# A change to a kernel

A Trainium2 kernel in Tile. Each change is traced through the code before it is run; then its result is given, and at the end why.

## The inputs

The reference program's inputs, by name, type and shape:

~~~text
L0_attn_x: float32 [4, 512, 256]
L0_attn_wq_codes: float32 [256, 2048]
L0_attn_wq_scales: float32 [8, 2048]
L0_attn_bq: float32 [2048]
L0_attn_wk_codes: float32 [256, 2048]
L0_attn_wk_scales: float32 [8, 2048]
L0_attn_bk: float32 [2048]
L0_attn_wv_codes: float32 [256, 2048]
L0_attn_wv_scales: float32 [8, 2048]
L0_attn_bv: float32 [2048]
L0_attn_wo_codes: float32 [2048, 256]
L0_attn_wo_scales: float32 [64, 256]
L0_attn_bo: float32 [256]
L0_ffn_router_w: float32 [64, 256]
L0_ffn_router_bias: float32 [64]
L0_ffn_gate_w: float32 [64, 64, 256]
L0_ffn_up_w: float32 [64, 64, 256]
L0_ffn_down_w: float32 [64, 256, 64]
L0_ffn_sh_gate_w: float32 [2, 256, 256]
L0_ffn_sh_up_w: float32 [2, 256, 256]
L0_ffn_sh_down_w: float32 [2, 256, 256]
~~~

## The kernel

This version passes the check below. Lines that stand in the diff are not repeated here, as marked.

~~~python
# ... lines 1 to 4 stand in the diff
from concourse.masks import make_identity
from concourse._compat import with_exitstack
F32 = mybir.dt.float32
FR = mybir.dt.float32r
BF = mybir.dt.bfloat16
U32 = mybir.dt.uint32
AF = mybir.ActivationFunctionType
ALU = mybir.AluOpType
AX = mybir.AxisListType
PSUM = bass.MemoryType.PSUM
DRAM = bass.MemoryType.DRAM
B, S, D = 4, 512, 256
H, HD = 16, 128
N = B * S
NT = N // 128
TB = S // 128
# ... lines 21 to 39 stand in the diff
        PE.matmul(o, lhsT=lh, rhs=rl, start=False, stop=False)
# ... lines 41 to 56 stand in the diff
    POOL.memset(mhalf, -0.5)
    ones = const.tile([128, 128], BF)
    POOL.memset(ones, 1.0)
    trif = const.tile([128, 128], F32)
    POOL.memset(trif, 1.0)
# ... lines 62 to 122 stand in the diff
                PE.matmul(lg3[:, i, :], lhsT=xf[:, c, i * 128:(i + 1) * 128], rhs=rw[:, c, :],
# ... lines 124 to 216 stand in the diff
        tk = pool.tile([128, G], F32, name="tk")
# ... lines 218 to 417 stand in the diff
    ins, args = {}, []
    for name, v in arrays.items():
        v = np.ascontiguousarray(v)
        ins[f"in_{name}"] = v
        args.append(nc.dram_tensor(f"in_{name}", v.shape, mybir.dt.from_np(v.dtype), kind="ExternalInput").ap())
    args.append(nc.dram_tensor("out_0", (B, S, D), F32, kind="ExternalOutput").ap())
    with tile.TileContext(nc) as tc:
        macaron_kernel(tc, *args)
    r = run_bass_kernel_spmd(nc, [ins], core_ids=[0])
    return r.results[0]["out_0"]
~~~

## The check

Each version is built for the chip and then run in the instruction-level simulator with its race detector on. The run must end, and the outputs must be finite and agree with the reference within bounds. A version can fail by a data race, a semaphore race, a deadlock, NaN or inf, wrong values, a read of memory that it has not written, or a refusal by the build. The simulator fills memory that was never written with NaN and refuses most reads of bytes that still belong to an earlier tile. Tile gives a tile its slot at its first write; tiles of one tag take their slots in the order in which the code first writes them, while other ready work may be reordered; a deadlock over slots is found when the kernel is built. The race detector takes semaphore waits and drains, with what follows from them, as order. Queue order serves between TensorE's matmuls and transposes, except in the row-tile case below; on another engine it does not order a compute instruction's write after an earlier compute instruction's read, whatever the distance. It also counts as data races, when nothing orders them, two engines on one PSUM bank and 32-partition quadrant, reads included; two matmuls from different row tiles of one tiling mode into one bank and quadrant; and two Pool instructions in which different Q7 cores both read or both write the same 16 partitions, the cores being counted from each operand's start partition. A wait on an engine's compute instruction covers its earlier compute instructions. Most reads of SBUF or PSUM bytes last written under another tensor's name are refused, padding included.

## Change 1, to the kernel above

~~~diff
--- before.py
+++ after.py
@@ -1,4 +1,5 @@
 from contextlib import ExitStack
+from itertools import cycle
 import concourse.bass as bass
 import concourse.tile as tile
 from concourse import mybir
@@ -21,19 +22,22 @@
 E, K, F, CAP = 64, 4, 64, 32
 G = E // 4
 NSLOT = E * CAP
+XW = D + 2 * E
 NEG = -3.0e38
 ISQ = 1.0 / (HD ** 0.5)
 EPS = 1e-5
+XB, HB, WB, PB, TBUF, SH2, WE1, WE2, NSA = 3, 1, 2, 5, 3, 2, 5, 8, 2
 @with_exitstack
-def macaron_kernel(ctx, tc, x_in, wc_in, ws_in, bqkv_in, rows_in, rw_in, gu_in, dn_in, sh_in, out):
+def macaron_kernel(ctx, tc, x_in, cqk_in, sqk_in, cvo_in, svo_in, bqkv_in, rows_in, rw_in, gu_in, dn_in, sh_in, out):
     nc = tc.nc
     PE, ACT, DVE, POOL = nc.tensor, nc.scalar, nc.vector, nc.gpsimd
     const = ctx.enter_context(tc.tile_pool(name="const", bufs=1))
     common = ctx.enter_context(tc.tile_pool(name="common", bufs=1))
     psum = ctx.enter_context(tc.tile_pool(name="psum", bufs=1, space=PSUM))
     dram = ctx.enter_context(tc.tile_pool(name="dram", bufs=1, space=DRAM))
-    def bank(tag, bufs):
-        t = psum.tile([128, 512], F32, name=tag, tag=tag, bufs=bufs)
+    NB = dict(pj=3, s=2, pt=2, av=1)
+    def bank(tag):
+        t = psum.tile([128, 512], F32, name=tag, tag=tag, bufs=NB[tag])
         return t
     def mm3(o, lh, ll, rh, rl, start, stop):
         PE.matmul(o, lhsT=lh, rhs=rh, start=start, stop=False)
@@ -41,16 +45,15 @@
         PE.matmul(o, lhsT=ll, rhs=rh, start=False, stop=stop)
     xs = const.tile([128, NT, D], F32)
     xv = x_in.rearrange("b (i p) d -> p (b i) d", p=128)
-    for b in range(B):
-        nc.sync.dma_start(xs[:, b * TB:(b + 1) * TB, :], xv[:, b * TB:(b + 1) * TB, :])
+    for t in range(TB):
+        (nc.sync if t % 2 == 0 else nc.scalar).dma_start(xs[:, t, :], xv[:, t, :])
     rw = const.tile([128, 2, E], F32)
-    nc.sync.dma_start(rw, rw_in)
+    nc.scalar.dma_start(rw, rw_in)
     rbias = const.tile([128, E], F32)
     nc.sync.dma_start(rbias, rows_in[0:1, 0:E].partition_broadcast(128))
-    obias = const.tile([128, D], F32)
-    nc.sync.dma_start(obias, rows_in[0:1, E:E + D].partition_broadcast(128))
     bqkv = const.tile([128, 3, H], F32)
     nc.sync.dma_start(bqkv, bqkv_in)
+    obias = const.tile([128, D], F32)
     ident = const.tile([128, 128], F32)
     make_identity(nc, ident)
     mhalf = const.tile([128, TB], F32)
@@ -62,61 +65,68 @@
     POOL.affine_select(out=trif, in_=trif, pattern=[[1, 128]], compare_op=ALU.is_gt, fill=0.0, base=0, channel_multiplier=-1)
     tri = const.tile([128, 128], BF)
     DVE.scalar_tensor_tensor(tri, ident, -64.0, trif, ALU.mult, ALU.add)
-    key0 = const.tile([128, TB, E], F32)
-    POOL.iota(key0, pattern=[[0, TB], [-CAP, E]], base=NSLOT - 64, channel_multiplier=0, allow_small_or_imprecise_dtypes=True)
-    ramp = const.tile([128, NT], F32)
-    POOL.iota(ramp, pattern=[[-128, NT]], base=N, channel_multiplier=-1, allow_small_or_imprecise_dtypes=True)
+    rampr = const.tile([E, S], F32)
+    POOL.iota(rampr, pattern=[[-1, S]], base=N, channel_multiplier=0, allow_small_or_imprecise_dtypes=True)
+    t4 = const.tile([128, NT], F32)
+    POOL.iota(t4, pattern=[[K * 128, NT]], base=0, channel_multiplier=K, allow_small_or_imprecise_dtypes=True)
+    before = const.tile([E, E], BF)
+    POOL.tensor_copy(before, trif[0:E, 0:E])
+    identb = const.tile([128, 128], BF)
+    POOL.tensor_copy(identb, ident)
     mask4 = const.tile([128, 4], F32)
-    POOL.memset(mask4, 0.5)
+    POOL.memset(mask4, 1.0)
     POOL.affine_select(out=mask4, in_=mask4, pattern=[[-32, 4]], compare_op=ALU.is_ge, fill=0.0, base=0, channel_multiplier=1)
     POOL.affine_select(out=mask4, in_=mask4, pattern=[[32, 4]], compare_op=ALU.is_ge, fill=0.0, base=31, channel_multiplier=-1)
-    zrow = const.tile([1, D + E], F32)
-    POOL.memset(zrow, 0.0)
+    zrow = const.tile([1, XW], F32)
+    POOL.memset(zrow[:, 0:D + E], 0.0)
+    POOL.memset(zrow[:, D + E:XW], float(N * K))
+    zero = const.tile([128, D], F32)
+    POOL.memset(zero, 0.0)
     shh = const.tile([128, 3072], FR)
     shl = const.tile([128, 3072], FR)
-    xw_d = [dram.tile([N + 1, D + E], F32, name=f"xw{f}") for f in range(2)]
-    y_d = [dram.tile([NSLOT + 1, D], F32, name=f"y{f}") for f in range(2)]
-    wq_d = dram.tile([8, 128, 2, 2048], F32)
-    for f in range(2):
-        nc.sync.dma_start(y_d[f][NSLOT:NSLOT + 1, :], zrow[:, 0:D])
-        nc.sync.dma_start(xw_d[f][N:N + 1, :], zrow)
-    rt = []
-    for f in range(2):
-        rt.append(dict(
-            slot=const.tile([128, NT, K], U32, name=f"slot{f}", tag="slot", bufs=2),
-            cnt=None,
-            top=None,
-        ))
-    def layernorm(b, tag):
+    xw_d = [dram.tile([N + 1, XW], F32, name=f"xw{f}") for f in range(2)]
+    z_d = [dram.tile([N * K, D], F32, name=f"z{f}") for f in range(2)]
+    wqk_d = dram.tile([H, 128, 1024], F32)
+    wvo_d = dram.tile([H // 2, 2, 128, 1024], F32)
+    rt = [dict(cnt=None, top=None) for f in range(2)]
+    nx = {}
+    def layernorm(b, key, ffn, tag="pj"):
         mv = common.tile([128, TB, 2], F32, name="mv", bufs=2)
+        rs = common.tile([128, TB], F32, name="rs", bufs=2)
+        rstd = common.tile([128, TB], F32, name="rstd", bufs=2)
         for i in range(TB):
             st = common.tile([128, 6], F32, name="st", bufs=2)
             DVE.bn_stats(st, xs[:, b * TB + i, :])
             DVE.bn_aggr(mv[:, i, :], st)
-        rs = common.tile([128, TB], F32, name="rs", bufs=2)
         DVE.tensor_scalar(rs, mv[:, :, 1], EPS, None, ALU.add)
-        rstd = common.tile([128, TB], F32, name="rstd", bufs=2)
         POOL.tensor_tensor(rstd, rs, mhalf, ALU.pow)
+        yield
         xn = common.tile([128, TB, D], F32, name="xn", bufs=1)
         for i in range(TB):
             DVE.tensor_scalar(xn[:, i, :], xs[:, b * TB + i, :], mv[:, i, 0:1], rstd[:, i:i + 1], ALU.subtract, ALU.mult)
-        xh = common.tile([128, 2, S], FR, name="xh", bufs=2)
-        xl = common.tile([128, 2, S], FR, name="xl", bufs=2)
-        xf = common.tile([128, 2, S], F32, name="xf", bufs=1) if tag == "ffn" else None
+        yield
+        xh = common.tile([128, 2, S], FR, name="xh", bufs=XB)
+        xl = common.tile([128, 2, S], FR, name="xl", bufs=XB)
+        xf = common.tile([128, 2, S], F32, name="xf", bufs=1) if ffn else None
         for c in range(2):
-            p = bank("pj", 2)
+            p = bank(tag)
             for i in range(TB):
                 PE.transpose(p[:, i * 128:(i + 1) * 128], xn[:, i, c * 128:(c + 1) * 128], ident)
-            if xf is not None:
+            if ffn:
                 ACT.copy(xf[:, c, :], p)
             ACT.copy(xh[:, c, :], p)
-            DVE.tensor_tensor(xl[:, c, :], p, xh[:, c, :].bitcast(F32), ALU.subtract)
-        return xn, xf, xh, xl
-    def routing(f, b, xn, xf):
+            if ffn:
+                POOL.tensor_tensor(xl[:, c, :], xf[:, c, :], xh[:, c, :].bitcast(F32), ALU.subtract)
+            else:
+                DVE.tensor_tensor(xl[:, c, :], p, xh[:, c, :].bitcast(F32), ALU.subtract)
+            yield
+        nx[key] = (xn, xf, xh, xl)
+    def routing(f, b, tag="pj"):
         R = rt[f]
+        xn, xf, _, _ = nx[f, b]
         nc.sync.dma_start(
             xw_d[f][b * S:(b + 1) * S, 0:D].rearrange("(i p) d -> p i d", p=128), xn)
-        lg = bank("pj", 2)
+        lg = bank(tag)
         lg3 = lg[:, 0:TB * E].rearrange("p (i e) -> p i e", e=E)
         for i in range(TB):
             for c in range(2):
@@ -124,93 +134,97 @@
                           start=c == 0, stop=c == 1)
         lb = common.tile([128, TB, E], F32, name="lb")
         DVE.tensor_tensor(lb, lg3, rbias[:, None, :].to_broadcast([128, TB, E]), ALU.add)
-        m8 = common.tile([128, TB, 8], F32, name="m8")
-        for i in range(TB):
-            DVE.max(m8[:, i, :], lb[:, i, :])
-        POOL.memset(m8[:, :, K:8], NEG)
-        mr = common.tile([128, TB, E], F32, name="mr")
-        for i in range(TB):
-            DVE.match_replace(mr[:, i, :], m8[:, i, :], lb[:, i, :], -3.3e38)
-        sel = common.tile([128, TB, E], BF, name="sel")
-        DVE.tensor_tensor(sel, lb, mr, ALU.not_equal)
         mx = common.tile([128, TB], F32, name="mx")
         DVE.tensor_reduce(mx, lg3, AX.X, ALU.max)
         ex = common.tile([128, TB, E], F32, name="ex")
         DVE.tensor_tensor(ex, lg3, mx[:, :, None].to_broadcast([128, TB, E]), ALU.subtract)
+        yield
+        m8 = common.tile([128, TB, 8], F32, name="m8")
+        for i in range(TB):
+            DVE.max(m8[:, i, :], lb[:, i, :])
+        POOL.memset(m8[:, :, K:8], NEG)
+        mr = common.tile([128, TB, E], F32, name="mr")
+        for i in range(TB):
+            DVE.match_replace(mr[:, i, :], m8[:, i, :], lb[:, i, :], -3.3e38)
+        sel = common.tile([128, TB, E], BF, name="sel")
+        DVE.tensor_tensor(sel, lb, mr, ALU.not_equal)
+        yield
+        tp = psum.tile([128, 1024], BF, name="selp", tag=tag, bufs=NB[tag])
+        for i in range(TB):
+            PE.transpose(tp[0:E, i * 128:(i + 1) * 128], sel[:, i, :], identb)
+        wk = common.tile([E, CAP + S], F32, name="wk")
+        if R["top"] is None:
+            POOL.memset(wk[:, 0:CAP], 0.0)
+        else:
+            DVE.tensor_copy(wk[:, 0:CAP], R["top"])
+        DVE.scalar_tensor_tensor(wk[:, CAP:CAP + S], rampr, float(-b * S), tp[0:E, 0:S], ALU.add, ALU.mult)
+        selt = common.tile([E, S], BF, name="selt")
+        ACT.copy(selt, tp[0:E, 0:S])
+        top = common.tile([E, CAP], F32, name="top", bufs=2)
+        for r in range(CAP // 8):
+            DVE.max(top[:, 8 * r:8 * r + 8], wk)
+            if r < CAP // 8 - 1:
+                DVE.match_replace(wk, top[:, 8 * r:8 * r + 8], wk, -1.0)
+        R["top"] = top
+        yield
+        wd = common.tile([128, TB, 2, E], F32, name="wd")
         ACT.activation(ex, ex, AF.Exp)
         DVE.tensor_tensor(ex, ex, sel, ALU.mult)
         sm = common.tile([128, TB], F32, name="sm")
         DVE.tensor_reduce(sm, ex, AX.X, ALU.add)
         rsm = common.tile([128, TB], F32, name="rsm")
         DVE.reciprocal(rsm, sm)
-        DVE.tensor_tensor(ex, ex, rsm[:, :, None].to_broadcast([128, TB, E]), ALU.mult)
+        DVE.scalar_tensor_tensor(wd[:, :, 0, :], ex, 0.5, rsm[:, :, None].to_broadcast([128, TB, E]), ALU.mult, ALU.mult)
+        kp = bank(tag)
+        kp3 = kp[:, 0:TB * E].rearrange("p (i e) -> p i e", e=E)
+        for i in range(TB):
+            PE.matmul(kp3[:, i, :], lhsT=selt[:, i * 128:(i + 1) * 128], rhs=before, start=True, stop=True)
+        DVE.tensor_tensor(wd[:, :, 1, :], kp3, t4[:, b * TB:(b + 1) * TB, None].to_broadcast([128, TB, E]), ALU.add)
         nc.sync.dma_start(
-            xw_d[f][b * S:(b + 1) * S, D:D + E].rearrange("(i p) e -> p i e", p=128), ex)
-        pre = common.tile([128, TB, E], BF, name="pre")
-        if R["cnt"] is None:
-            POOL.memset(pre[:, 0, :], 0.0)
-        else:
-            DVE.tensor_copy(pre[:, 0, :], R["cnt"])
-        for i in range(1, TB):
-            DVE.tensor_tensor(pre[:, i, :], pre[:, i - 1, :], sel[:, i - 1, :], ALU.add)
-        cnt = common.tile([128, E], BF, name="cnt", bufs=2)
-        DVE.tensor_tensor(cnt, pre[:, TB - 1, :], sel[:, TB - 1, :], ALU.add)
-        R["cnt"] = cnt
-        rk = bank("pj", 2)
-        rk3 = rk[:, 0:TB * E].rearrange("p (i e) -> p i e", e=E)
-        PE.matmul(rk[:, 0:TB * E], lhsT=tri, rhs=sel.rearrange("p i e -> p (i e)"), start=True, stop=False)
-        PE.matmul(rk[:, 0:TB * E], lhsT=ones, rhs=pre.rearrange("p i e -> p (i e)"), start=False, stop=True)
-        ky = common.tile([128, TB, E], F32, name="ky")
-        DVE.tensor_tensor(ky, key0, rk3, ALU.subtract)
-        DVE.scalar_tensor_tensor(ky, rk3, -32.5, ky, ALU.is_lt, ALU.mult)
-        k8 = common.tile([128, TB, 8], F32, name="k8")
-        for i in range(TB):
-            DVE.max(k8[:, i, :], ky[:, i, :])
-        DVE.tensor_scalar(R["slot"][:, b * TB:(b + 1) * TB, :], k8[:, :, 0:K], -1.0, float(NSLOT), ALU.mult, ALU.add)
-        kt = common.tile([128, TB, E], F32, name="kt")
-        DVE.tensor_tensor(kt, sel, ramp[:, b * TB:(b + 1) * TB, None].to_broadcast([128, TB, E]), ALU.mult)
-        tp = bank("pj", 2)
-        for i in range(TB):
-            PE.transpose(tp[0:E, i * 128:(i + 1) * 128], kt[:, i, :], ident)
-        wk = common.tile([E, CAP + S], F32, name="wk")
-        if R["top"] is None:
-            POOL.memset(wk[:, 0:CAP], 0.0)
-        else:
-            DVE.tensor_copy(wk[:, 0:CAP], R["top"])
-        ACT.copy(wk[:, CAP:CAP + S], tp[0:E, :])
-        top = common.tile([E, CAP], F32, name="top", bufs=2)
-        for r in range(CAP // 8):
-            DVE.max(top[:, 8 * r:8 * r + 8], wk)
-            if r < CAP // 8 - 1:
-                DVE.match_replace(wk, top[:, 8 * r:8 * r + 8], wk, -1.0)
-        R["top"] = top
-    def shared_ffn(b, xh, xl):
-        hh = common.tile([128, 4, S], FR, name="hh")
-        hl = common.tile([128, 4, S], FR, name="hl")
-        for fc in range(4):
-            gp = bank("s", 2)
-            up = bank("pt", 2)
-            for o, base in ((gp, 0), (up, 1024)):
-                for c in range(2):
-                    sl = slice(base + c * 512 + fc * 128, base + c * 512 + fc * 128 + 128)
-                    mm3(o, shh[:, sl], shl[:, sl], xh[:, c, :], xl[:, c, :], c == 0, c == 1)
-            sg = common.tile([128, S], F32, name="sg", bufs=2)
-            ACT.activation(sg, gp, AF.Silu)
-            hf = common.tile([128, S], F32, name="hf", bufs=2)
-            DVE.tensor_tensor(hf, sg, up, ALU.mult)
-            ACT.copy(hh[:, fc, :], hf)
-            DVE.tensor_tensor(hl[:, fc, :], hf, hh[:, fc, :].bitcast(F32), ALU.subtract)
-        for i in range(TB):
-            op = bank("o", 1)
+            xw_d[f][b * S:(b + 1) * S, D:XW].rearrange("(i p) e -> p i e", p=128),
+            wd.rearrange("p i u e -> p i (u e)"))
+        yield
+    HS = S // 2
+    def shared_ffn(f, b, tags=("pj",)):
+        _, _, xh, xl = nx[f, b]
+        tg = cycle(tags)
+        for half in range(2):
+            ts_ = slice(half * HS, half * HS + HS)
+            hh = common.tile([128, 4, HS], FR, name="hh", bufs=HB)
+            hl = common.tile([128, 4, HS], FR, name="hl", bufs=HB)
             for fc in range(4):
-                sl = slice(i * 128, (i + 1) * 128)
-                ws = slice(2048 + fc * 256, 2048 + fc * 256 + 256)
-                mm3(op[:, 0:D], hh[:, fc, sl], hl[:, fc, sl], shh[:, ws], shl[:, ws], fc == 0, fc == 3)
-            xt = xs[:, b * TB + i, :]
-            DVE.scalar_tensor_tensor(xt, op[:, 0:D], 0.5, xt, ALU.mult, ALU.add)
-    def experts(f, pool):
+                gp = bank(next(tg))
+                for base in (0, 1):
+                    o = gp[:, base * HS:base * HS + HS]
+                    for c in range(2):
+                        sl = slice(base * 1024 + c * 512 + fc * 128, base * 1024 + c * 512 + fc * 128 + 128)
+                        mm3(o, shh[:, sl], shl[:, sl], xh[:, c, ts_], xl[:, c, ts_], c == 0, c == 1)
+                sg = common.tile([128, HS], F32, name="sg", bufs=2)
+                ACT.activation(sg, gp[:, 0:HS], AF.Silu)
+                hf = common.tile([128, HS], F32, name="hf", bufs=2)
+                DVE.tensor_tensor(hf, sg, gp[:, HS:2 * HS], ALU.mult)
+                ACT.copy(hh[:, fc, :], hf)
+                POOL.tensor_tensor(hl[:, fc, :], hf, hh[:, fc, :].bitcast(F32), ALU.subtract)
+                yield
+            op = bank(next(tg))
+            for i in range(2):
+                for fc in range(4):
+                    sl = slice(i * 128, (i + 1) * 128)
+                    ws = slice(2048 + fc * 256, 2048 + fc * 256 + 256)
+                    mm3(op[:, i * D:i * D + D], hh[:, fc, sl], hl[:, fc, sl], shh[:, ws], shl[:, ws], fc == 0, fc == 3)
+            t0 = b * TB + half * 2
+            xt = xs[:, t0:t0 + 2, :]
+            DVE.scalar_tensor_tensor(xt, op.rearrange("p (i d) -> p i d", i=2), 0.5, xt, ALU.mult, ALU.add)
+            yield
+    def clear(f):
+        for q in range(4):
+            nc.sync.dma_start(
+                z_d[f][q * N:(q + 1) * N, :].rearrange("(p r) d -> p r d", p=128),
+                zero[:, None, :].to_broadcast([128, N // 128, D]))
+            yield
+    def experts(f, pool, wbufs):
         R = rt[f]
-        tp = bank("pj", 2)
+        tp = bank("pt")
         PE.transpose(tp[0:CAP, 0:E], R["top"], ident[0:E, 0:E])
         tki = pool.tile([128, G], U32, name="tki")
         tv = tp[0:CAP, 0:E].rearrange("c (g j) -> c j g", j=4)
@@ -218,200 +232,386 @@
         for j in range(4):
             DVE.tensor_scalar(tk[32 * j:32 * j + 32, :], tv[:, j, :], 0.0, -1.0, ALU.max, ALU.mult)
         DVE.tensor_scalar(tki, tk, float(N), None, ALU.add)
-        for g in range(G):
-            wgu = pool.tile([128, 2, 4, 2 * F], F32, name="wgu", bufs=3)
+        scat = []
+        T = {}
+        yield
+        def take(g):
+            wgu = pool.tile([128, 2, 4, 2 * F], F32, name="wgu", bufs=wbufs)
             nc.sync.dma_start(wgu, gu_in[g])
-            wdn = pool.tile([64, 4, D], F32, name="wdn", bufs=3)
-            nc.sync.dma_start(wdn, dn_in[g])
-            xg = pool.tile([128, D + E], F32, name="xg", bufs=4)
+            if g % 2 == 0:
+                wdn = pool.tile([128, 4, D], F32, name="wdn", bufs=(wbufs + 1) // 2)
+                nc.sync.dma_start(wdn, dn_in[g // 2])
+                T["dn"] = wdn
+            wdn = T["dn"]
+            xg = pool.tile([128, XW], F32, name="xg", bufs=5)
             POOL.indirect_dma_start(out=xg, out_offset=None, in_=xw_d[f],
                                     in_offset=bass.IndirectOffsetOnAxis(ap=tki[:, g:g + 1], axis=0))
-            ws4 = pool.tile([128, 4], F32, name="ws4", bufs=2)
-            DVE.tensor_tensor(ws4, xg[:, D + 4 * g:D + 4 * g + 4], mask4, ALU.mult)
-            wsl = pool.tile([128, 1], F32, name="wsl", bufs=4)
-            DVE.tensor_reduce(wsl, ws4, AX.X, ALU.add)
-            tp = bank("pj", 2)
+            T[g] = [wgu, wdn, xg]
+        def turn(g):
+            xg = T[g][2]
+            tp = bank("pt")
             for c in range(2):
                 PE.transpose(tp[:, c * 128:(c + 1) * 128], xg[:, c * 128:(c + 1) * 128], ident)
-            xgt = pool.tile([128, 2, 128], F32, name="xgt", bufs=2)
+            xgt = pool.tile([128, 2, 128], F32, name="xgt", bufs=3)
             ACT.copy(xgt.rearrange("p c s -> p (c s)"), tp[:, 0:256])
-            gu = bank("s", 2)
+            wp = pool.tile([128, 2, 4], F32, name="wp", bufs=2)
+            xv_ = xg[:, D:XW].rearrange("p (u e) -> p u e", u=2)[:, :, 4 * g:4 * g + 4]
+            DVE.tensor_tensor(wp, xv_, mask4[:, None, :].to_broadcast([128, 2, 4]), ALU.mult)
+            wsl = pool.tile([128, 2], F32, name="wsl", bufs=5)
+            DVE.tensor_reduce(wsl, wp, AX.X, ALU.add)
+            dst = pool.tile([128, 1], U32, name="dst", bufs=5)
+            DVE.tensor_copy(dst, wsl[:, 1:2])
+            T[g] += [xgt, wsl, dst]
+        def widen(g):
+            wgu, _, _, xgt = T[g][:4]
+            gu = bank("s")
             for c in range(2):
                 for j in range(4):
                     PE.matmul(gu[32 * j:32 * j + 32, 0:2 * F], lhsT=xgt[:, c, 32 * j:32 * j + 32],
                               rhs=wgu[:, c, j, :], start=c == 0, stop=c == 1)
             sg = pool.tile([128, F], F32, name="esg", bufs=2)
             ACT.activation(sg, gu[:, 0:F], AF.Silu)
-            h = pool.tile([128, F], F32, name="eh", bufs=2)
-            DVE.tensor_tensor(h, sg, gu[:, F:2 * F], ALU.mult)
-            hp = bank("av", 1)
-            PE.transpose(hp[0:64, 0:128], h, ident)
-            ht = pool.tile([64, 128], F32, name="eht", bufs=2)
-            ACT.copy(ht, hp[0:64, 0:128])
-            yp = bank("pt", 2)
+            if g % 2 == 0:
+                T["h"] = pool.tile([128, 2, F], F32, name="eh", bufs=2)
+            DVE.tensor_tensor(T["h"][:, g % 2, :], sg, gu[:, F:2 * F], ALU.mult)
+        def narrow(g):
+            _, wdn, _, _, wsl, dst = T.pop(g)
+            hb = slice(64 * (g % 2), 64 * (g % 2) + 64)
+            if g % 2 == 0:
+                hp = bank("av")
+                PE.transpose(hp[:, 0:128], T["h"].rearrange("p u f -> p (u f)"), ident)
+                ht = pool.tile([128, 128], F32, name="eht", bufs=2)
+                ACT.copy(ht, hp[:, 0:128])
+                T["ht"] = ht
+            ht = T["ht"]
+            yp = bank("pt")
             for j in range(4):
-                PE.matmul(yp[32 * j:32 * j + 32, 0:D], lhsT=ht[:, 32 * j:32 * j + 32], rhs=wdn[:, j, :],
+                PE.matmul(yp[32 * j:32 * j + 32, 0:D], lhsT=ht[hb, 32 * j:32 * j + 32], rhs=wdn[hb, j, :],
                           start=True, stop=True)
-            ys = pool.tile([128, D], F32, name="ys", bufs=3)
-            DVE.tensor_scalar(ys, yp[:, 0:D], wsl, None, ALU.mult)
-            nc.sync.dma_start(y_d[f][g * 128:(g + 1) * 128, :], ys)
-    def combine(f, b, pool, store):
-        R = rt[f]
+            ys = pool.tile([128, D], F32, name="ys", bufs=4)
+            DVE.tensor_scalar(ys, yp[:, 0:D], wsl[:, 0:1], None, ALU.mult)
+            ins = POOL.indirect_dma_start(out=z_d[f], out_offset=bass.IndirectOffsetOnAxis(ap=dst, axis=0),
+                                          in_=ys, in_offset=None, bounds_check=N * K - 1, oob_is_err=False).ins
+            for p in scat:
+                tc.declare_no_dep(ins, p, reason="every result has a row of its own")
+            scat.append(ins)
+        for g in range(G + 5):
+            for lag, fn in ((0, take), (2, turn), (3, widen), (5, narrow)):
+                if 0 <= g - lag < G:
+                    fn(g - lag)
+            yield
+    def combine(f, b, pool, tag, bufs, store):
         for i in range(TB):
             t = b * TB + i
-            gy = pool.tile([128, K, D], F32, name="gy", bufs=3)
+            gz = pool.tile([128, K, D], F32, name="gz", tag=tag, bufs=bufs)
+            nc.sync.dma_start(gz, z_d[f][t * 128 * K:(t + 1) * 128 * K, :].rearrange("(p k) d -> p k d", k=K))
             for k in range(K):
-                POOL.indirect_dma_start(out=gy[:, k, :], out_offset=None, in_=y_d[f],
-                                        in_offset=bass.IndirectOffsetOnAxis(ap=R["slot"][:, t, k:k + 1], axis=0))
-            for k in range(K):
-                DVE.tensor_tensor(xs[:, t, :], xs[:, t, :], gy[:, k, :], ALU.add)
+                DVE.tensor_tensor(xs[:, t, :], xs[:, t, :], gz[:, k, :], ALU.add)
             if store:
                 nc.sync.dma_start(out[b, i * 128:(i + 1) * 128, :], xs[:, t, :])
-    with ExitStack() as c1:
-        p1 = c1.enter_context(tc.tile_pool(name="ffn1", bufs=1))
-        pw = c1.enter_context(tc.tile_pool(name="prep", bufs=1))
-        shf = pw.tile([128, 3072], F32, name="shf")
-        nc.sync.dma_start(shf, sh_in)
-        ACT.copy(shh, shf)
-        DVE.tensor_tensor(shl, shf, shh.bitcast(F32), ALU.subtract)
-        for b in range(B):
-            xn, xf, xh, xl = layernorm(b, "ffn")
-            routing(0, b, xn, xf)
-            shared_ffn(b, xh, xl)
-        experts(0, p1)
-        bvb = pw.tile([128, H, 128], F32, name="bvb")
-        DVE.tensor_copy(bvb, bqkv[:, 2, :, None].to_broadcast([128, H, 128]))
-        bp = bank("o", 1)
-        for pr in range(8):
-            wc = pw.tile([128, 2048], F32, name="wc")
-            nc.scalar.dma_start(wc, wc_in[pr])
-            ws = pw.tile([128, 2048], F32, name="wsc")
-            for q in range(4):
-                nc.scalar.dma_start(ws[32 * q:32 * q + 32, :], ws_in[pr, q:q + 1, :].partition_broadcast(32))
-            POOL.tensor_tensor(wc, wc, ws, ALU.mult)
-            hl = pw.tile([128, 2, 2048], FR, name="whl")
-            ACT.copy(hl[:, 0, :], wc)
-            DVE.tensor_tensor(hl[:, 1, :], wc, hl[:, 0, :].bitcast(F32), ALU.subtract)
-            nc.scalar.dma_start(wq_d[pr], hl.bitcast(F32))
-            for h in range(2):
-                PE.matmul(bp[:, 0:D], lhsT=bvb[:, 2 * pr + h, :], rhs=wc[:, 1536 + h * 256:1536 + h * 256 + 256],
-                          start=pr == 0 and h == 0, stop=pr == 7 and h == 1)
+            yield
+    st_ = {}
+    def product(codes, scales, factor=None):
+        wc = common.tile([128, 512], F32, name="wc", bufs=2)
+        nc.sync.dma_start(wc, codes)
+        ws = common.tile([128, 512], F32, name="wsc", bufs=2)
+        for q in range(4):
+            nc.sync.dma_start(ws[32 * q:32 * q + 32, :], scales[q:q + 1, :].partition_broadcast(32))
+        if factor is not None:
+            POOL.tensor_scalar(ws[:, 0:256], ws[:, 0:256], factor, None, ALU.mult)
+        POOL.tensor_tensor(wc, wc, ws, ALU.mult)
+        return wc
+    def split(w, hi, lo):
+        ACT.copy(hi, w)
+        POOL.tensor_tensor(lo, w, hi.bitcast(F32), ALU.subtract)
+    def head_weights(b, h):
+        wqk = common.tile([128, 2, 2, 256], FR, name="wqk", bufs=2)
+        flat = wqk.rearrange("p m u f -> p (m u f)").bitcast(F32)
+        if b == 0:
+            wc = product(cqk_in[h], sqk_in[h], ISQ)
+            split(wc.rearrange("p (m f) -> p m f", m=2), wqk[:, :, 0, :], wqk[:, :, 1, :])
+            nc.sync.dma_start(wqk_d[h], flat)
+        else:
+            nc.sync.dma_start(flat, wqk_d[h])
+        st_[b, h, "w"] = wqk
+        st_[b, h, "qk"] = [None, None]
+    def pair_weights(b, pr):
+        t = []
+        for m, name in ((0, "wv"), (1, "wo")):
+            w = common.tile([128, 2, 2, 256], FR, name=name, bufs=2)
+            flat = w.rearrange("p u c f -> p (u c f)").bitcast(F32)
+            if b == 0:
+                wc = product(cvo_in[pr, m], svo_in[pr, m])
+                split(wc, w[:, 0].rearrange("p c f -> p (c f)"), w[:, 1].rearrange("p c f -> p (c f)"))
+                nc.sync.dma_start(wvo_d[pr, m], flat)
+                if m == 1:
+                    st_[pr, "wo"] = wc
+            else:
+                nc.sync.dma_start(flat, wvo_d[pr, m])
+            t.append(w)
+        st_[b, pr] = t
+    def bias_out(pr):
+        wc = st_.pop((pr, "wo"))
+        bp = bank("pj")
+        for h in range(2):
+            bvb = common.tile([128, 128], F32, name="bvb", bufs=2)
+            DVE.tensor_copy(bvb, bqkv[:, 2, 2 * pr + h:2 * pr + h + 1].to_broadcast([128, 128]))
+            PE.matmul(bp[:, 0:D], lhsT=bvb, rhs=wc[:, h * 256:h * 256 + 256], start=h == 0, stop=h == 1)
         DVE.tensor_tensor(obias, obias, bp[:, 0:D], ALU.add)
-        for b in range(B):
-            combine(0, b, p1, False)
-    with ExitStack() as c2:
-        at = c2.enter_context(tc.tile_pool(name="attn", bufs=1))
-        for b in range(B):
-            _, _, xh, xl = layernorm(b, "attn")
-            DVE.tensor_tensor(xs[:, b * TB:(b + 1) * TB, :], xs[:, b * TB:(b + 1) * TB, :],
-                              obias[:, None, :].to_broadcast([128, TB, D]), ALU.add)
-            for pr in range(8):
-                wv_ = wq_d[pr].rearrange("p u (m c f) -> p u m c f", m=4, c=2)
-                wvt = at.tile([128, 2, 2, 256], FR, name="wvt", bufs=2)
-                nc.sync.dma_start(wvt.bitcast(F32), wv_[:, :, 2, :, :])
-                vh = at.tile([128, TB, 256], FR, name="vh", bufs=2)
-                vl = at.tile([128, TB, 256], FR, name="vl", bufs=2)
-                for i2 in range(TB // 2):
-                    p = bank("pj", 2)
-                    for i in range(2):
-                        sl = slice((2 * i2 + i) * 128, (2 * i2 + i + 1) * 128)
-                        for c in range(2):
-                            mm3(p[:, i * 256:(i + 1) * 256], xh[:, c, sl], xl[:, c, sl],
-                                wvt[:, 0, c, :], wvt[:, 1, c, :], c == 0, c == 1)
-                    vs = slice(2 * i2, 2 * i2 + 2)
-                    ACT.copy(vh[:, vs, :], p.rearrange("p (i f) -> p i f", i=2))
-                    DVE.tensor_tensor(vl[:, vs, :], p.rearrange("p (i f) -> p i f", i=2), vh[:, vs, :].bitcast(F32), ALU.subtract)
-                for hh_ in range(2):
-                    h = 2 * pr + hh_
-                    hs = slice(hh_ * 128, hh_ * 128 + 128)
-                    wqk = at.tile([128, 2, 2, 2, 128], FR, name="wqk", bufs=2)
-                    for m in range(2):
-                        for u in range(2):
-                            nc.sync.dma_start(wqk[:, u, m].bitcast(F32), wv_[:, u, m, :, hs])
-                    wo = at.tile([128, 2, 256], FR, name="wo", bufs=2)
-                    nc.sync.dma_start(wo.bitcast(F32), wv_[:, :, 3, hh_, :])
-                    qk = []
-                    for m in range(2):
-                        p = bank("pj", 2)
-                        for c in range(2):
-                            mm3(p, wqk[:, 0, m, c, :], wqk[:, 1, m, c, :], xh[:, c, :], xl[:, c, :], c == 0, c == 1)
-                        th = at.tile([128, S], FR, name=f"qkh{m}", bufs=2)
-                        tl = at.tile([128, S], FR, name=f"qkl{m}", bufs=2)
-                        bias = bqkv[:, m, h:h + 1]
-                        ACT.activation(th, p, AF.Identity, bias=bias)
-                        DVE.scalar_tensor_tensor(tl, p, bias, th.bitcast(F32), ALU.add, ALU.subtract)
-                        qk.append((th, tl))
-                    (qh, ql), (kh, kl) = qk
-                    sums = at.tile([128, TB], F32, name="sums", bufs=2)
-                    ps_ = []
-                    for i in range(TB):
-                        sl = slice(i * 128, (i + 1) * 128)
-                        sp = bank("s", 2)
-                        mm3(sp, qh[:, sl], ql[:, sl], kh, kl, True, True)
-                        nm = at.tile([128, 1], F32, name="nm", bufs=4)
-                        DVE.tensor_reduce(nm, sp, AX.X, ALU.max)
-                        nm2 = at.tile([128, 1], F32, name="nm2", bufs=4)
-                        DVE.tensor_scalar(nm2, nm, -ISQ, None, ALU.mult)
-                        p = at.tile([128, S], F32, name="p", bufs=5)
-                        ACT.activation(p, sp, AF.Exp, bias=nm2, scale=ISQ, accum_out=sums[:, i:i + 1])
-                        ps_.append(p)
-                    rec = at.tile([128, TB], F32, name="rec", bufs=2)
-                    DVE.reciprocal(rec, sums)
-                    av = bank("av", 1)
-                    for kc in range(TB):
-                        pt = bank("pt", 2)
-                        for i in range(TB):
-                            PE.transpose(pt[:, i * 128:(i + 1) * 128], ps_[i][:, kc * 128:(kc + 1) * 128], ident)
-                        th = at.tile([128, S], FR, name="pth", bufs=3)
-                        tl = at.tile([128, S], FR, name="ptl", bufs=3)
-                        ACT.copy(th, pt)
-                        DVE.tensor_tensor(tl, pt, th.bitcast(F32), ALU.subtract)
-                        mm3(av, vh[:, kc, hs], vl[:, kc, hs], th, tl, kc == 0, kc == TB - 1)
-                    ah = at.tile([128, S], FR, name="ah", bufs=2)
-                    al = at.tile([128, S], FR, name="al", bufs=2)
-                    ACT.copy(ah, av)
-                    DVE.tensor_tensor(al, av, ah.bitcast(F32), ALU.subtract)
-                    for i in range(TB):
-                        sl = slice(i * 128, (i + 1) * 128)
-                        if i % 2 == 0:
-                            op = bank("o", 1)
-                        os_ = op[:, (i % 2) * 256:(i % 2) * 256 + 256]
-                        mm3(os_, ah[:, sl], al[:, sl], wo[:, 0, :], wo[:, 1, :], True, True)
-                        xt = xs[:, b * TB + i, :]
-                        DVE.scalar_tensor_tensor(xt, os_, rec[:, i:i + 1], xt, ALU.mult, ALU.add)
-            xn, xf, xh, xl = layernorm(b, "ffn")
-            routing(1, b, xn, xf)
-            shared_ffn(b, xh, xl)
+    def project_v(b, pr, i2):
+        _, _, xh, xl = nx["a", b]
+        wv = st_[b, pr][0]
+        if i2 == 0:
+            st_[b, pr] += [at.tile([128, TB, 256], FR, name=nm_, bufs=2) for nm_ in ("vh", "vl")]
+        vh, vl = st_[b, pr][2:4]
+        p = bank("pj")
+        for i in range(2):
+            sl = slice((2 * i2 + i) * 128, (2 * i2 + i + 1) * 128)
+            for c in range(2):
+                mm3(p[:, i * 256:(i + 1) * 256], xh[:, c, sl], xl[:, c, sl],
+                    wv[:, 0, c, :], wv[:, 1, c, :], c == 0, c == 1)
+        vs = slice(2 * i2, 2 * i2 + 2)
+        p3 = p.rearrange("p (i f) -> p i f", i=2)
+        ACT.copy(vh[:, vs, :], p3)
+        DVE.tensor_tensor(vl[:, vs, :], p3, vh[:, vs, :].bitcast(F32), ALU.subtract)
+    def project_qk(b, h, m, at):
+        _, _, xh, xl = nx["a", b]
+        wqk = st_[b, h, "w"]
+        p = bank("pj")
+        for c in range(2):
+            cs = slice(c * 128, c * 128 + 128)
+            mm3(p, wqk[:, m, 0, cs], wqk[:, m, 1, cs], xh[:, c, :], xl[:, c, :], c == 0, c == 1)
+        th = at.tile([128, S], FR, name=f"qkh{m}", bufs=2)
+        tl = at.tile([128, S], FR, name=f"qkl{m}", bufs=2)
+        bias = bqkv[:, m, h:h + 1]
+        ACT.activation(th, p, AF.Identity, bias=bias)
+        DVE.scalar_tensor_tensor(tl, p, bias, th.bitcast(F32), ALU.add, ALU.subtract)
+        st_[b, h, "qk"][m] = (th, tl)
+    def scores(u, j, at):
+        b, h, hf_ = u
+        (qh, ql), (kh, kl) = st_[b, h, "qk"]
+        if j == 0:
+            st_[u] = dict(p=[], sums=at.tile([128, 2], F32, name="sums", bufs=4),
+                          rec=at.tile([128, 2], F32, name="rec", bufs=4))
+        i = 2 * hf_ + j
+        sl = slice(i * 128, (i + 1) * 128)
+        sp = bank("s")
+        mm3(sp, qh[:, sl], ql[:, sl], kh, kl, True, True)
+        nm = at.tile([128, 1], F32, name="nm", bufs=4)
+        DVE.tensor_reduce(nm, sp, AX.X, ALU.max, negate=True)
+        p = at.tile([128, S], F32, name="p", bufs=PB)
+        ACT.activation(p, sp, AF.Exp, bias=nm, accum_out=st_[u]["sums"][:, j:j + 1])
+        st_[u]["p"].append(p)
+    def turn_p(u, j, at):
+        t = st_[u]
+        pt = bank("pt")
+        for c in range(2):
+            for i in range(2):
+                kc = 2 * j + c
+                PE.transpose(pt[:, c * 256 + i * 128:c * 256 + (i + 1) * 128],
+                             t["p"][i][:, kc * 128:(kc + 1) * 128], ident)
+        th = at.tile([128, 2, 256], FR, name="pth", bufs=TBUF)
+        tl = at.tile([128, 2, 256], FR, name="ptl", bufs=TBUF)
+        pt3 = pt.rearrange("p (c q) -> p c q", c=2)
+        ACT.copy(th, pt3)
+        DVE.tensor_tensor(tl, pt3, th.bitcast(F32), ALU.subtract)
+        t["pt", j] = (th, tl)
+        if j == 1:
+            DVE.reciprocal(t["rec"], t["sums"])
+    def attend(u, j, at):
+        b, h, hf_ = u
+        t = st_[u]
+        hs = slice((h % 2) * 128, (h % 2) * 128 + 128)
+        _, _, vh, vl = st_[b, h // 2]
+        th, tl = t["pt", j]
+        if j == 0:
+            t["av"] = bank("av")[:, 0:256]
+        for c in range(2):
+            kc = 2 * j + c
+            mm3(t["av"], vh[:, kc, hs], vl[:, kc, hs], th[:, c, :], tl[:, c, :], kc == 0, kc == TB - 1)
+        if j == 1:
+            ah = at.tile([128, 256], FR, name="ah", bufs=2)
+            al = at.tile([128, 256], FR, name="al", bufs=2)
+            ACT.copy(ah, t["av"])
+            DVE.tensor_tensor(al, t["av"], ah.bitcast(F32), ALU.subtract)
+            t["a"] = (ah, al)
+    def project_out(u, j):
+        b, h, hf_ = u
+        t = st_[u]
+        ah, al = t["a"]
+        wo = st_[b, h // 2][1]
+        sl = slice(j * 128, (j + 1) * 128)
+        op = bank("pj")[:, 0:D]
+        mm3(op, ah[:, sl], al[:, sl], wo[:, 0, h % 2, :], wo[:, 1, h % 2, :], True, True)
+        xt = xs[:, b * TB + 2 * hf_ + j, :]
+        DVE.scalar_tensor_tensor(xt, op, t["rec"][:, j:j + 1], xt, ALU.mult, ALU.add)
+        if j == 1:
+            del st_[u]
+    def chain(*gens):
+        for g_ in gens:
+            yield from g_
+    def run(*gens):
+        for g_ in gens:
+            for _ in g_:
+                pass
+    def out_bias(b):
+        xb = xs[:, b * TB:(b + 1) * TB, :]
+        DVE.tensor_tensor(xb, xb, obias[:, None, :].to_broadcast([128, TB, D]), ALU.add)
+        yield
+    def lazy(fn, *args):
+        yield from fn(*args)
+    def weave(*gens):
+        todo = sorted((((k + 0.5) / n, q) for q, (_, n) in enumerate(gens) for k in range(n)))
+        for _, q in todo:
+            next(gens[q][0], None)
+            yield
+        for g_, _ in gens:
+            yield from g_
+    c1 = ExitStack()
+    p1 = c1.enter_context(tc.tile_pool(name="ffn1", bufs=1))
+    shf = []
+    for m in range(3):
+        t = p1.tile([128, 1024], F32, name="shf", tag="wl", bufs=3)
+        nc.sync.dma_start(t, sh_in[:, m * 1024:(m + 1) * 1024])
+        shf.append(t)
+        if m == 0:
+            nc.sync.dma_start(xs[:, TB:2 * TB, :], xv[:, TB:2 * TB, :])
+    for b in range(2, B):
+        nc.sync.dma_start(xs[:, b * TB:(b + 1) * TB, :], xv[:, b * TB:(b + 1) * TB, :])
+    nc.sync.dma_start(obias, rows_in[0:1, E:E + D].partition_broadcast(128))
+    for f in range(2):
+        nc.sync.dma_start(xw_d[f][N:N + 1, :], zrow)
+    def split_shared():
+        for m in range(3):
+            ms = slice(m * 1024, (m + 1) * 1024)
+            ACT.copy(shh[:, ms], shf[m])
+            POOL.tensor_tensor(shl[:, ms], shf[m], shh[:, ms].bitcast(F32), ALU.subtract)
+            yield
+    run(layernorm(0, (0, 0), True, "pt"), split_shared(), routing(0, 0, "s"))
+    POOL.tensor_scalar(bqkv[:, 0, :], bqkv[:, 0, :], ISQ, None, ALU.mult)
+    main = chain(*[lazy(fn, *a_) for b in range(1, B)
+                   for fn, a_ in ((layernorm, (b, (0, b), True, "pt")), (routing, (0, b, "s")))])
+    run(weave((main, 8 * (B - 1)), (chain(*[lazy(shared_ffn, 0, b, ("pj", "av", "pj")) for b in range(NSA)]), 10 * NSA),
+              (clear(0), 4)))
+    run(weave((experts(0, p1, WE1), G + 6), (chain(*[lazy(shared_ffn, 0, b, ("pj",)) for b in range(NSA, B)]), 10 * (B - NSA))))
+    run(combine(0, 0, p1, "wgu", WE1, False))
+    head_weights(0, 0)
+    pair_weights(0, 0)
+    c1.close()
+    c2 = ExitStack()
+    at = c2.enter_context(tc.tile_pool(name="attn", bufs=1))
+    heads = [(b, h) for b in range(B) for h in range(H)]
+    bg = []
+    def nsteps(first, last, gen, steps):
+        bg.append([first, last, gen, steps, 0])
+    for b in range(B):
+        nsteps(max(16 * b, 16) - 1, max(16 * b, 16), lazy(out_bias, b), 1)
+    nsteps(0, 9, chain(*[lazy(combine, 0, b, common, "gz", 1, False) for b in range(1, B)]), 12)
+    nsteps(20, 30, lazy(clear, 1), 4)
+    for b in range(1, B):
+        nsteps(16 * b - 6, 16 * b - 3, lazy(layernorm, b, ("a", b), False), 4)
+    for b in range(B - 1):
+        e0 = 16 * (b + 1) + 2
+        gens = [lazy(layernorm, b, (1, b), True), lazy(routing, 1, b)]
+        n = 8
+        if b < SH2:
+            gens.append(lazy(shared_ffn, 1, b))
+            n += 10
+        nsteps(e0, e0 + 12, chain(*gens), n)
+    def advance(it, frac):
+        for e in bg:
+            first, last, gen, steps, done = e
+            if it < first:
+                continue
+            want = steps + 1 if it >= last else int((it + frac - first) / (last - first) * steps)
+            while e[4] < want:
+                e[4] += 1
+                try:
+                    next(gen)
+                except StopIteration:
+                    e[4] = 10 ** 9
+    run(layernorm(0, ("a", 0), False, "pt"))
+    L = len(heads)
+    units = [(b, h, q) for b, h in heads for q in range(2)]
+    def ahead(n, s_):
+        if n >= L:
+            return
+        b, h = heads[n]
+        if s_ == 0:
+            if n > 0:
+                head_weights(b, h)
+                if h % 2 == 0:
+                    pair_weights(b, h // 2)
+        if h % 2 == 0:
+            if s_ < 2:
+                project_qk(b, h, s_, at)
+            else:
+                project_v(b, h // 2, s_ - 2)
+        elif s_ % 2 == 0:
+            project_qk(b, h, s_ // 2, at)
+        if b == 0 and h % 2 == 1 and s_ == 1:
+            bias_out(h // 2)
+    for s_ in range(4):
+        ahead(0, s_)
+    M = len(units)
+    with tc.manual_schedule(engines={mybir.EngineType.PE}):
+        for n in range(M + 3):
+            for j in range(2):
+                if n < M:
+                    scores(units[n], j, at)
+                if 0 <= n - 1 < M:
+                    turn_p(units[n - 1], j, at)
+                ahead(n // 2 + 1, 2 * (n % 2) + j)
+                q = n - 1 if j == 1 else n - 2
+                if 0 <= q < M:
+                    attend(units[q], 1 - j, at)
+                q = n - 2 if j == 1 else n - 3
+                if 0 <= q < M:
+                    project_out(units[q], 1 - j)
+                advance(n // 2, (2 * (n % 2) + j) / 4)
+    for e in bg:
+        run(e[2])
+    c2.close()
     with ExitStack() as c3:
         p3 = c3.enter_context(tc.tile_pool(name="ffn2", bufs=1))
-        experts(1, p3)
+        run(layernorm(B - 1, (1, B - 1), True, "pt"), routing(1, B - 1, "s"))
+        run(experts(1, p3, WE2))
+        for b in range(SH2, B):
+            run(shared_ffn(1, b, ("pj",)))
         for b in range(B):
-            combine(1, b, p3, True)
+            run(combine(1, b, p3, "wgu", WE2, True))
 def kernel(**inputs):
     import numpy as np
     import concourse.bacc as bacc
     from concourse.bass_utils import run_bass_kernel_spmd
     a = {k: np.asarray(v) for k, v in inputs.items()}
+    def heads(w):
+        return w.reshape(2, -1, 8, 2, 128).transpose(2, 1, 3, 0, 4).reshape(8, -1, 512)
     def pairs(w):
-        return w.reshape(2, -1, 8, 256).transpose(2, 1, 0, 3)
-    codes = [pairs(a[f"L0_attn_w{m}_codes"]) for m in "qkv"]
-    codes.append(a["L0_attn_wo_codes"].reshape(8, 2, 128, 256).transpose(0, 2, 1, 3))
-    scales = [pairs(a[f"L0_attn_w{m}_scales"]) for m in "qkv"]
-    scales.append(a["L0_attn_wo_scales"].reshape(8, 2, 4, 256).transpose(0, 2, 1, 3))
+        return w.reshape(2, -1, 8, 256).transpose(2, 1, 0, 3).reshape(8, -1, 512)
+    def rows2(w):
+        return w.reshape(8, 2, -1, 256).transpose(0, 2, 1, 3).reshape(8, -1, 512)
+    def both(x, y):
+        return np.stack([x, y], axis=1)
+    def by_head(x, y):
+        t = both(x, y)
+        t = t.reshape(8, 2, -1, 2, 256).transpose(0, 3, 2, 1, 4)
+        return t.reshape(16, -1, 512)
+    qk = [by_head(*[heads(a[f"L0_attn_w{m}_{k}"]) for m in "qk"]) for k in ("codes", "scales")]
+    vo = [both(pairs(a[f"L0_attn_wv_{k}"]), rows2(a[f"L0_attn_wo_{k}"])) for k in ("codes", "scales")]
     bq = np.stack([a[f"L0_attn_b{m}"].reshape(H, HD).T for m in "qkv"], axis=1)
     rows = np.concatenate([a["L0_ffn_router_bias"], a["L0_attn_bo"]])[None, :]
     rw = a["L0_ffn_router_w"].T.reshape(2, 128, E).transpose(1, 0, 2)
     gu = np.stack([a["L0_ffn_gate_w"], a["L0_ffn_up_w"]], axis=1)
     gu = gu.reshape(G, 4, 2, F, 2, 128).transpose(0, 5, 4, 1, 2, 3).reshape(G, 128, 2, 4, 2 * F)
-    dn = a["L0_ffn_down_w"].reshape(G, 4, D, F).transpose(0, 3, 1, 2)
+    dn = a["L0_ffn_down_w"].reshape(G // 2, 2, 4, D, F).transpose(0, 1, 4, 2, 3).reshape(G // 2, 128, 4, D)
     def dmaj(w):
         return w.reshape(512, D).T.reshape(2, 128, 512).transpose(1, 0, 2).reshape(128, 1024)
     shd = a["L0_ffn_sh_down_w"].transpose(0, 2, 1).reshape(4, 128, D).transpose(1, 0, 2).reshape(128, 1024)
     sh = np.concatenate([dmaj(a["L0_ffn_sh_gate_w"]), dmaj(a["L0_ffn_sh_up_w"]), shd], axis=1)
     arrays = dict(
         x=a["L0_attn_x"],
-        wc=np.concatenate(codes, axis=2).reshape(8, 128, 2048),
-        ws=np.concatenate(scales, axis=2).reshape(8, 4, 2048),
+        cqk=qk[0], sqk=qk[1], cvo=vo[0], svo=vo[1],
         bqkv=bq, rows=rows, rw=rw, gu=gu, dn=dn, sh=sh,
     )
     nc = bacc.Bacc("TRN2", target_bir_lowering=False, num_devices=1)
~~~

### Trace

1. The diff, in order.
 - Header and constants: `cycle`, `XW = 384`, and the tuple `XB, HB, WB, PB, TBUF, SH2, WE1, WE2, NSA`. PSUM tags become pj 3, s 2, pt 2, av 1.
 - Loads: the first batch of `xs` is split over two queues; the other batches and `obias` move later.
 - Constants: `key0` and `ramp` go; `rampr`, `t4`, `before`, `identb` and `zero` come; `mask4` becomes 1.0. `y_d` is replaced by `z_d`, with one row per token and rank.
 - `layernorm`, `routing` and `shared_ffn` become generators. Routing now writes weight and destination row into `xw_d`.
 - `experts`: stages `take`, `turn`, `widen`, `narrow` with lags 0, 2, 3, 5; `wdn` and `eh` now hold a pair of groups; results are scattered.
 - `combine` reads `z_d` densely.
 - Attention: units of half a head, with PE order fixed by `manual_schedule`.
 - Host: weights repacked.

2. PSUM. 3+2+2+1 = 8 banks of 2 KiB. `selp`, `[128, 1024]` BF, is also 2 KiB. The BF transposes write runs of 128, even and aligned, which the Trainium skill (PSUM) gives as the case where each element lands at its own address. Closed.

3. SBUF, last phase.
 - `const`: 16384 + 24576 + 8640 = 49600 bytes.
 - `common`: `xn`, `xh`, `xl`, `xf` 32768; routing tiles 9312; small statistics 256; `hh`, `hl` 8192; `sg`, `hf` 4096; `wc`, `wsc` 8192; `wqk`, `wv`, `wo` 24576; `bvb` 1024; `gz` 4096. The sum is 92512.
 - `ffn2` with `WE2 = 8`: `wgu` 32768, `wdn` 16384, `xg` 7680, `xgt` 3072, `wp`/`wsl`/`dst` 384, `esg`/`eh`/`eht` 2560, `ys` 4096, `tk`/`tki` 128. The sum is 67072.
 - The total is 209184 against about 212,800 usable: about 3,600 bytes to spare. `ffn1` sums to 62976 and `attn` to 59776, both smaller.

4. Routing indices. `rampr` less `b*S`, times the selection bit, gives `N - token`; `tki` becomes the token, or N for an empty place. `before[e', e]` is 1 for e' < e, so `kp3` is the rank 0..3 among the chosen experts, and `t4` adds 4·token. Row N of `xw_d` carries 8192 in its second part, past `bounds_check=N * K - 1`, so an empty place stores nothing. The clear supplies zeros for dropped places. These values agree.

5. Are `nx` entries set before use? `main` takes 8 steps a batch. `shared_ffn(0, 1)` starts at its step 11, position 10.5/20 = 0.525; by then `main` has made 13 of 24 steps, past step 5 where `nx[0, 1]` is set. `xh` has 3 slots; the fourth is written at position about 0.77, after `shared_ffn(0, 0)` ended at 0.475. Closed.

6. Attention slots. `wo` has 2 slots; pair p+1 is first written at n = 4p+2, j = 0, while the last `project_out` of pair p-1 stands later in the same trip. Can that deadlock? The PE instructions between are `project_qk` and `attend`, which read `wqk`, `pth` and `vh`, not the new `wo`. PE therefore reaches `project_out` and the slot frees. `p` holds 4 live of 5, `pth` 2 of 3, `ah` 2 of 2. No cycle.

7. Expert pipeline, slots. `wdn` has 3 slots in phase one; load m+3 comes in trip 2m+6, before `narrow(2m+1)` of the same trip. Nothing that `narrow(2m+1)` needs depends on that load, so it only waits. `wgu` is live for 4 trips of 5 slots.

8. Expert pipeline, names. `wgu`, `wdn`, `xg`, `xgt`, `wsl` and `dst` are kept per group in `T[g]`, but `T["h"]` and `T["ht"]` are single entries. Does `narrow` find the right one? The writer:
 `if g % 2 == 0: T["h"] = pool.tile([128, 2, F], F32, name="eh", bufs=2)`
 followed by a write to `T["h"][:, g % 2, :]`. The reader, for even g:
 `PE.transpose(hp[:, 0:128], T["h"].rearrange("p u f -> p (u f)"), ident)`.
 The order in one trip is `((0, take), (2, turn), (3, widen), (5, narrow))`.
 - Trip 3: `widen(0)` makes eh#0 and writes half 0.
 - Trip 4: `widen(1)` writes half 1 of eh#0, now complete. `narrow` has not begun.
 - Trip 5: `widen(2)` comes first. It replaces `T["h"]` by eh#1 and writes only `[:, 0, :]`. Then `narrow(0)` transposes `T["h"]`, which is eh#1, all 128 columns.
 - Columns 64 to 127 of eh#1 are written by `widen(3)` in trip 6, later in the code.

9. Does any dependency make the transpose wait for `widen(3)`? Dependencies are tracked in traced order, so a read traced before the write waits only for earlier writes; the later write waits for the read. In slot 1 the bytes of half 1 have had no writer. If eh#1 takes slot 0 instead, they are bytes of eh#0, another tile's name. Either way the read covers 64 columns that this tile never wrote.

10. Does it recur? In trip 7 `widen(4)` makes eh#2 and `narrow(2)` reads that, again half written. Only the last pair is read from its own tile. `narrow(0)` would moreover use group 2's activations from rows 0 to 63 with group 0's down weights, and `narrow(1)`, through the stale `T["ht"]`, would use rows 64 to 127, which come from the unwritten columns. So wrong values and NaN would follow if the read were let through.

11. `T["ht"]`: `narrow(g)` sets it for even g and `narrow(g+1)` reads it next trip with no other setter between. That entry is sound in itself.

12. Scatters: `declare_no_dep` names only pairs of scatters, whose valid rows differ by token and rank; the edge to `clear` stays. No fault is shown there.

13. Weighing. Slots, space and indices close. The half-written `eh` tile is read on every schedule, at the first `narrow` of phase one, before any output exists. The forecast is a refusal for a read of memory not written by that tile; NaN reaching the scattered rows is the second description of the same fault, and wrong pairing of groups the third.

Verdict before the run: it reads memory that it has not written, or goes out of bounds (chance of passing: 4 in 100).

### Result

The version produced NaN or inf.

~~~text
NonfiniteError: av_1229 has 8192 nan elements, 50%
~~~

## Trying a fix

Steps 8 to 10 found it: `av_1229` is likely the first `hp`, whose `hp[:, 0:128]` holds 16384 elements; eh#1's unwritten half transposes into rows 64 to 127, 8192 NaN, 50%. Each pair needs its own entry in `T`, keeping the lags.

~~~diff
--- before.py
+++ after.py
@@ -273,6 +273,6 @@
             ACT.activation(sg, gu[:, 0:F], AF.Silu)
             if g % 2 == 0:
-                T["h"] = pool.tile([128, 2, F], F32, name="eh", bufs=2)
-            DVE.tensor_tensor(T["h"][:, g % 2, :], sg, gu[:, F:2 * F], ALU.mult)
+                T["h", g // 2] = pool.tile([128, 2, F], F32, name="eh", bufs=2)
+            DVE.tensor_tensor(T["h", g // 2][:, g % 2, :], sg, gu[:, F:2 * F], ALU.mult)
         def narrow(g):
             _, wdn, _, _, wsl, dst = T.pop(g)
@@ -280,5 +280,5 @@
             if g % 2 == 0:
                 hp = bank("av")
-                PE.transpose(hp[:, 0:128], T["h"].rearrange("p u f -> p (u f)"), ident)
+                PE.transpose(hp[:, 0:128], T.pop(("h", g // 2)).rearrange("p u f -> p (u f)"), ident)
                 ht = pool.tile([128, 128], F32, name="eht", bufs=2)
                 ACT.copy(ht, hp[:, 0:128])
~~~

`narrow(0)` in trip 5 now reads eh#0, both halves written in trips 3 and 4. `eh` needs no third slot: eh#2 is first written in trip 7, after that read, and space is unchanged. The remaining risk is what the early stop hid: order between unordered scatters and the dense read of `z_d`, then attention and phase two. The build had already accepted the slots, so a pass is likely. Chance of passing: 85 in 100.

The patched version passed the check.

The pass bears out the cause, and the patch cures it: each `narrow` for an even group transposes its own pair's finished tile. It adds no wait beyond those on that tile and gives up no part of the change. Calling `narrow` before `widen` in the stage tuple would give it the right tile too. The order between the scatters and the dense read of `z_d`, left open by that forecast, passed the check; the patched version was not run on a chip.

## Why change 1 failed

The rule comes from the code: a Python entry names the last tile put in it, and a read traced before a write does not wait for it. The kernel before the change used a local `h`, written and transposed within one pass of the loop.

A chip would be harmed too: by the code, group 2's activations would meet group 0's down weights. No chip run was made.

The trace in hindsight. The fault was found, but its predicted form was not the one that came. Step 8 decided it.

Step 13 is false in "a refusal for a read of memory not written by that tile": the read was let through, and the run stopped on NaN. It ranked NaN second and placed it at the scattered rows; the message meets it earlier, likely in the transpose's output.

The result points to fresh bytes in step 9's open slot question, as far as half NaN shows. The patched version keeps `T["ht"]`, which step 11 cleared.

To carry over. When a loop is split into stages with different lags, check for each value kept under one shared name whether a later group's writer stage is traced before an earlier group's reader stage; here the lags 3 and 5 with a new tile every second group, and `widen` before `narrow` in the stage tuple, did that.
